# A change to a kernel

A Trainium2 kernel in raw Bass. Each change is traced through the code before it is run; then its result is given, and at the end why.

## The inputs

From the reference program:

~~~python
kernel_name = 'mk_audio_tower_d1_tok_audfeat256_r4_4c1b69'
~~~

The reference program's inputs, by name, type and shape:

~~~text
x: float32 [8, 4, 375]
L0_tok_W1: float32 [64, 4]
L0_tok_b1: float32 [64]
L0_tok_W2: float32 [64, 64]
L0_tok_b2: float32 [64]
L0_tok_W3: float32 [64, 4]
L0_tok_b3: float32 [64]
L0_tok_W4: float32 [64, 64]
L0_tok_b4: float32 [64]
L0_attn_edge_index: int32 [2, 16384]
L0_attn_edge_attr: float32 [16384, 3]
L0_attn_Wq: float32 [64, 64]
L0_attn_bq: float32 [64]
L0_attn_Wk: float32 [64, 64]
L0_attn_bk: float32 [64]
L0_attn_Wv: float32 [64, 64]
L0_attn_bv: float32 [64]
L0_attn_Wo: float32 [64, 64]
L0_attn_bo: float32 [64]
L0_attn_We: float32 [3, 8]
L0_attn_be: float32 [8]
L0_ffn_W_gat: float32 [64, 16]
L0_ffn_att_src: float32 [4, 4]
L0_ffn_att_dst: float32 [4, 4]
L0_ffn_b_gat: float32 [16]
L0_ffn_ln_gamma: float32 [16]
L0_ffn_ln_beta: float32 [16]
L0_ffn_W1: float32 [4, 64, 128]
L0_ffn_b1: float32 [4, 128]
L0_ffn_W2: float32 [4, 128, 64]
L0_ffn_b2: float32 [4, 64]
L0_ffn_edge_index: int32 [2, 262144]
~~~

## The kernel

This version passes the check below. Parts that the changes do not touch are left out, as marked.

~~~python
from contextlib import ExitStack
import numpy as np
import concourse.bass as bass
from concourse import mybir
F32 = mybir.dt.float32
F16 = mybir.dt.float16
BF16 = mybir.dt.bfloat16
I32 = mybir.dt.int32
ALU = mybir.AluOpType
ACT = mybir.ActivationFunctionType
AX = mybir.AxisListType.X
MAX_ALL = bass.bass_isa.ReduceOp.max
B, DIN, L, D = 8, 4, 375, 64
STEPS = 8
H, HD = 8, 8
M = B * L
P = 125
KT = L // P
NT = M // P
GH, EX = 4, 4
GF = GH * EX
# ... lines 22 to 24 left out
E_GAT = 262144
JG = E_GAT // 128
LAST = M - 1
EPS = 1e-5
# ... lines 29 to 34 stand in the diff
SKIP = float(P * SLOTS + 72000)
GROUP = 64
PART, KEEP = 128, 48
NPART = JG // PART
# ... lines 39 to 49 left out
def constants():
# ... lines 51 to 53 left out
    q_ones = np.zeros((128, 1), np.float32)
    for h in range(H):
        pair, base = h // 2, 64 * (h % 2)
        for c, (qp, kp) in enumerate(zip(Q_PART, K_PART)):
            for d in range(HD):
                sel[h * HD + d, 0, qp, pair, base + c * HD + d] = 1
                sel[64 + h * HD + d, 1, kp, pair, base + c * HD + d] = 1
        for part in range(3):
            q_ones[base + BIAS_ROW + part] = 1
# ... lines 63 to 68 left out
    scale = np.ones((128, 1), np.float32)
    scale[:64] = HD ** -0.5
# ... lines 71 to 80 left out
def graph_transformer_block(nc, x, w_step, w_in, w_mix, w_c,
# ... lines 82 to 86 left out
    with ctx:
        def sb(name, shape, dt=F32):
            return ctx.enter_context(nc.sbuf_tensor(name, shape, dt))
        def sem(name):
            return ctx.enter_context(nc.semaphore(name))
# ... lines 92 to 96 left out
        ps = ctx.enter_context(nc.psum_tensor("ps", [128, 8, 512], F32))
# ... lines 98 to 112 left out
        q_ones = sb("q_ones", [128, 1])
        fold = sb("fold", [128, NT])
        kbias = sb("kbias", [128, 4, L], BF16)
        eye = sb("eye", [128, 128])
        eyeb = sb("eyeb", [128, 128], BF16)
        iota = sb("iota", [128, 512])
        qk_scale = sb("qk_scale", [128, 1])
# ... lines 120 to 127 left out
        def view(first, at, shape, dt=F32):
# ... lines 129 to 136 left out
        xn = sb("xn", [128, NT, D])
        sq = sb("sq", [128, NT, D])
        stat = sb("stat", [128, 4, NT])
        xT = add_in[0:D + 1, :, :].rearrange("p b l -> p (b l)")
        probs = view(0, 0, [2, KT, L])
        vv = view(2, 0, [2, KT, 32 * H])
        qst = view(3, 0, [2, 4, L], BF16)
        kst = view(3, L * 4, [2, 4, L], BF16)
        qk32 = view(5, 0, [L])
# ... lines 146 to 148 left out
        xb = view(5, 6 * L, [2, L])[0:D + 1]
        onT = view(5, 8 * L, [L])[0:D + 1]
        on = view(5, 9 * L, [KT, D])
# ... lines 152 to 154 left out
        maxT = sb("maxT", [3 * H // 2, 2, L], BF16)
# ... lines 156 to 165 left out
        bias = sb("bias", [128, KT, H])
        bparts = sb("bparts", [128, KT, H, 3], BF16)
# ... lines 168 to 180 left out
        lane_tmp = sb("lane_tmp", [128, 4, CAP])
        slot_i = sb("slot_i", [128, CAP], I32)
        own_tab = sb("own_tab", [128, SLOTS])
        own_list = sb("own_list", [128, CAP])
# ... lines 185 to 197 left out
        flags = sb("flags", [128, 5])
# ... lines 199 to 238 left out
        vec = sem("vec")
# ... lines 240 to 243 left out
        h_ready = sem("h_ready")
        slots_ready = sem("slots_ready")
        scattered = sem("scattered")
        table_in = sem("table_in")
# ... lines 248 to 262 left out
        bparts_ready = sem("bparts_ready")
        biasT_done = sem("biasT_done")
        biasT_ready = sem("biasT_ready")
        centred = sem("centred")
        squared = sem("squared")
        var_ready = sem("var_ready")
        std_ready = sem("std_ready")
        xn_ready = sem("xn_ready")
        xT_done = sem("xT_done")
# ... lines 272 to 277 stand in the diff
        score_full = sem("score_full")
        scoreT_full = sem("scoreT_full")
        max_done = sem("max_done")
# ... lines 281 to 284 left out
        maxT_ready = sem("maxT_ready")
# ... lines 286 to 288 left out
        kbias_ready = sem("kbias_ready")
# ... lines 290 to 295 left out
        lists_ready = sem("lists_ready")
# ... lines 297 to 307 left out
        flags_ready = sem("flags_ready")
# ... lines 309 to 320 left out
        g_res_out = sem("g_res_out")
        g_ends_in = sem("g_ends_in")
        ones_set = sem("ones_set")
# ... lines 324 to 330 stand in the diff
                self.eng, self.own, self.n = eng, own, 0
            def did(self, ins):
                ins.then_inc(self.own, 1)
                self.n += 1
            def settle(self):
                self.eng.wait_ge(self.own, self.n)
# ... lines 337 to 348 left out
        FIRST = [("qk", 0, 0), ("q0", 0, 0), ("k0", 0, 0), ("q1", 0, 0), ("k1", 0, 0), ("score", 0, 0), ("q2", 0, 0),
# ... lines 350 to 353 left out
        ASIDE = [[("qk", 2), ("max1", 0)], [("norm1", -1), ("q0", 2)], [("k0", 2), ("onT", -1)], [("q1", 2), ("v", 1)],
                 [("k1", 2), ("out", -1)], [("q2", 2), ("norm0", 0)], [("k2", 2), ("max0", 1)], [("q3", 2), ("k3", 2)]]
        NOT_SHARED = ("score", "exp", "pv", "hist", "owner6", "owner7")
        def order(ahead, extra, behind=1):
# ... lines 358 to 371 left out
            if not ahead:
                seq += [("norm1", 0, 0), ("onT", 0, 0), ("out", 0, 0)]
            return [step for step in seq if -behind <= step[2] <= ahead]
        def shared(seq):
            return sum(kind not in NOT_SHARED for kind, _, _ in seq)
        N_FIRST, N_ZERO, N_TURN = shared(FIRST), shared(order(2, "hist", 0)), shared(order(2, "hist"))
# ... lines 378 to 383 stand in the diff
                for par in (1, 0):
                    b = 2 * i + (2 - par)
                    body(b, par, (b - 1) * N_TURN + (N_FIRST + N_ZERO), 2, "hist")
            body(B - 3, 1, N_SIX - N_TURN, 2, "hist")
            body(B - 2, 0, N_SIX, 1, "owner6")
            body(B - 1, 1, N_SEVEN, 0, "owner7")
        @block.sync
        def _(sp):
# ... lines 392 to 397 left out
            sp.dma_start(last_edges.rearrange("(p l) a -> p (l a)", p=P), own_tab[0:P, 0:KT * 128]).then_inc(last_zeroed, 16)
            sp.dma_start(exchange.rearrange("(p s) a -> p (s a)", p=P), own_tab[0:P, :]).then_inc(exchange_zeroed, 16)
            for a, b_ in ((wmix[:, :], w_mix), (wc[:, :], w_c)):
                sp.dma_start(a, b_).then_inc(mix_in, 16)
            for a, b_ in ((sel[:, :, :, :, :], c_sel), (ext[:, :, :], c_ext), (q_ones[:, :], c_q_ones), (fold[:, :], c_fold),
                          (eyeb[:, :], c_eyeb), (qk_scale[:, :], c_scale), (hot[:, :, :], c_hot)):
# ... lines 404 to 416 left out
            with sp.Fori(0, B // 2) as i:
                for par in range(2):
                    for g, done in enumerate((max0_in, max1_in)):
                        sp.wait_ge(maxT_ready, 4 * i + 2 * par + g + 1)
                        for r in range(2):
                            for w in range(2):
                                to, at = 64 * w + MAX_ROW, 6 * w + 3 * r
                                sp.dma_start(qst[to:to + 3, par, 2 * g + r, :], maxT[at:at + 3, g, :]).then_inc(done, 16)
# ... lines 425 to 430 left out
            def group_in(i):
                take(sp, g_next, 1)
                for k, a in enumerate((gat_src, gat_dst)):
                    flat = a.rearrange("(o p) j -> o (p j)", o=1)
                    sp.dma_start(raw_i[:, k, :], flat[:, bass.ds(i * GROUP, GROUP)].to_broadcast([128, GROUP])).then_inc(g_raw_in, 16)
# ... lines 436 to 442 left out
        def _(pool):
            pool.memset(xaug[:, :, :], 1.0).then_inc(zeros_set, 1)
            pool.wait_ge(zeros_set, 1)
            pool.memset(own_tab[:, :], 0.0).then_inc(zeros_set, 1)
# ... lines 447 to 461 left out
            pool.sem_inc(last_written, 1)
            def gather_attributes():
                pool.wait_ge(last_ready, 1)
                for k in range(KT):
                    pool.indirect_dma_start(
                        out=attr[0:P, k, :], out_offset=None, in_=att_attr,
                        in_offset=bass.IndirectOffsetOnAxis(ap=last_i[0:P, k:k + 1], axis=0)).then_inc(attr_in, 16)
            pool.wait_ge(slots_ready, 1)
            pool.wait_ge(exchange_zeroed, 16)
            for c in range(CAP):
                if c == ATTR_AT:
                    gather_attributes()
                pool.indirect_dma_start(
                    out=exchange, out_offset=bass.IndirectOffsetOnAxis(ap=slot_i[:, c:c + 1], axis=0),
                    in_=lane_list[:, c:c + 1], in_offset=None,
                    bounds_check=P * SLOTS - 1, oob_is_err=False).then_inc(scattered, 16)
            pool.wait_ge(scattered, 16 * CAP)
            pool.dma_start(own_tab[0:P, :], exchange.rearrange("(p s) a -> p (s a)", p=P)).then_inc(table_in, 16)
            def gather_rows(n, done):
                for c in range(n):
                    pool.indirect_dma_start(
                        out=got[0:P, c, :], out_offset=None, in_=node_rows,
                        in_offset=bass.IndirectOffsetOnAxis(ap=src_idx[0:P, c:c + 1], axis=0)).then_inc(done, 16)
            def gather_ends(done):
                for t in range(NT):
                    pool.indirect_dma_start(
                        out=ends[0:P, t, :], out_offset=None, in_=edge_rows,
                        in_offset=bass.IndirectOffsetOnAxis(ap=end_idx[0:P, t:t + 1], axis=0)).then_inc(done, 16)
            pool.wait_ge(lists_ready, 1)
# ... lines 491 to 494 left out
            def landed(done, n, tell):
# ... lines 496 to 498 left out
                pool.sem_inc(tell, 1)
# ... lines 500 to 508 left out
        def _(pe):
            pe.wait_ge(tok_in, 64)
            for b in range(B):
                pe.matmul(ps[:, b, 0:L], win[0:6, :], xaug[0:6, b, :], start=True, stop=True).then_inc(tok_sum, 1)
            pe.wait_ge(state_zeroed, 1)
            with pe.Fori(1, STEPS) as r:
                for b in range(B):
                    pe.wait_ge(tok_state, (r - 1) * (2 * B) + 2 * (b + 1))
# ... lines 517 to 519 left out
            pe.wait_ge(tok_state, STEPS * 2 * B)
            for t in range(NT):
                b, k = divmod(t, KT)
                bank, col = divmod(t, 8)
                o = ps[0:P, bank, col * D:(col + 1) * D]
                pe.matmul(o, state[:, b, 1 + k * P:1 + (k + 1) * P], wmix[:, :], start=True, stop=False)
# ... lines 526 to 536 stand in the diff
                    for k in range(KT):
# ... lines 538 to 554 stand in the diff
                elif kind == "v":
                    for k in range(KT):
                        mm = pe.matmul(misc[0:P, (HD + 1) * H * k:(HD + 1) * H * (k + 1)],
                                       xb[:, par, k * P:(k + 1) * P], wv[:, :], start=True, stop=True)
                elif kind[0] in "qk" and len(kind) == 2:
                    side, pair = "qk".index(kind[0]), int(kind[1])
                    if kind == "q0":
                        pe.wait_ge(parts_ready, b + 1)
                    for part_ in range(3):
                        mm = pe.matmul(misc[:, 0:L], sel[:, side, part_, pair, :], parts[:, part_, :],
                                       start=(part_ == 0), stop=(part_ == 2))
                elif kind in ("max0", "max1"):
                    g = int(kind[3])
                    pe.wait_ge(negmax_ready, 2 * b + g + 1)
                    for k in range(KT):
                        mm = pe.matmul(misc[0:3 * H // 2, k * P:(k + 1) * P],
                                       nparts[0:P, g, k, :, :, :].rearrange("p w r c -> p (w r c)"),
                                       eyeb[0:P, 0:P], start=True, stop=True)
                elif kind in ("norm0", "norm1"):
                    g = int(kind[4])
                    pe.wait_ge(oT_ready, 2 * b + g + 2)
                    for k in range(KT):
                        mm = pe.matmul(misc[0:P, k * 128:(k + 1) * 128], oT[:, g, k * P:(k + 1) * P], eye[:, :],
                                       start=True, stop=True)
                elif kind == "onT":
                    for k in range(KT):
                        mm = pe.matmul(misc[0:D, k * P:(k + 1) * P], on[0:P, k, :], eye[0:P, 0:P],
                                       start=True, stop=True)
                elif kind == "out":
                    for k in range(KT):
# ... lines 585 to 592 stand in the diff
                    mm = pe.matmul(ps[0:P, t, 0:L], qst[base:base + 64, par, pair, t * P:(t + 1) * P],
                                   kst[base:base + 64, par, pair, :], start=True, stop=True)
                mm.then_inc(score_full, 1)
# ... lines 596 to 609 stand in the diff
                    if kind == "score":
                        pe.wait_ge(max_done, (b + 1) * H + k)
                        if extra == "hist":
# ... lines 613 to 617 left out
                        elif extra == "owner6" and k == 0:
                            pe.matmul(ps[0:P, 2, 384:384 + NT], clampT[:, 0:P], fold[:, :], start=True, stop=True)
                        scores(b + 1, 1 - par, k)
                    elif kind == "exp":
# ... lines 622 to 624 left out
                        for t in range(KT):
                            mm = pe.matmul(ps[0:P, 3 + t, 0:L], kst[base:base + 64, par, pair, t * P:(t + 1) * P],
                                           qst[base:base + 64, par, pair, :], start=True, stop=True)
                        mm.then_inc(scoreT_full, 1)
                    elif kind in ("hist", "owner6", "owner7"):
                        pass
                    elif kind == "pv":
# ... lines 632 to 634 left out
                        for t in range(KT):
                            mm = pe.matmul(ps[q0:q0 + 32, 6, 0:L], vv[0:P, par, t, 32 * k:32 * k + 32],
                                           probs[0:P, k % 2, t, :], start=(t == 0), stop=(t == KT - 1))
                        mm.then_inc(pv_done, 1)
                    else:
                        pass_through(kind, (par + off) % 2, n, b + off)
                        n = n + 1
            turns(pe, turn)
            pe.wait_ge(attn_added, B)
            turn_xn(2)
            pe.wait_ge(xT_ready, 16)
            for t in range(NT):
                mm = pe.matmul(ps[0:P, 7, t * GF:(t + 1) * GF], xT[0:D, t * P:(t + 1) * P], wgat[:, :],
                               start=True, stop=True)
            mm.then_inc(gat_done, 1)
            pe.sem_inc(y_full, EX)
            def hidden(b, e):
                pe.matmul(ps[:, e, 0:L], w1s[:, e, :], xT[:, bass.ds(b * L, L)], start=True, stop=True).then_inc(hid_full, 1)
            def outputs(b, e):
                pe.wait_ge(y_copied, b * EX + e + 1)
                for k in range(KT):
                    mm = pe.matmul(ps[0:P, 4 + e, k * D:(k + 1) * D], hid[:, e, k * P:(k + 1) * P], w2s[:, e, :],
                                   start=True, stop=True)
                mm.then_inc(y_full, 1)
# ... lines 659 to 666 left out
            for e in range(EX):
                pe.wait_ge(hid_ready, (B - 1) * EX + e + 1)
                outputs(B - 1, e)
            pe.wait_ge(flags_ready, 1)
            pe.wait_ge(hid_ready, B * EX)
            pe.matmul(ps[0:1, 0, 0:128], flags[:, 3:4], eye[:, :], start=True, stop=True).then_inc(flags_done, 1)
        @block.scalar
        def _(act):
# ... lines 675 to 680 left out
            for b in range(B):
                act.wait_ge(tok_sum, b + 1)
                own.did(act.activation(add_in[:, b, :], ps[:, b, 0:L], ACT.Copy))
# ... lines 684 to 686 left out
            with act.Fori(1, STEPS) as r:
                for b in range(B):
                    act.wait_ge(tok_sum, r * B + b + 1)
# ... lines 690 to 692 left out
            for k in range(3):
                act.activation(h[0:P, 8 * k:8 * k + 8, :].rearrange("p t d -> p (t d)"), ps[0:P, k, :], ACT.Relu).then_inc(h_ready, 1)
            def norm_part(n):
                act.wait_ge(centred, n)
                act.activation(sq[0:P, :, :], xn[0:P, :, :], ACT.Square).then_inc(squared, 1)
                act.wait_ge(var_ready, n)
                act.activation(stat[0:P, 3, :], stat[0:P, 2, :], ACT.Sqrt).then_inc(std_ready, 1)
                for b in range(B):
                    act.wait_ge(xT_done, (n - 1) * B + b + 1)
# ... lines 702 to 726 stand in the diff
            for kind, k, off in FIRST:
# ... lines 728 to 734 stand in the diff
                    if kind == "exp":
                        if k == 0 and ahead == 2:
                            batch_in(b + 2, par)
# ... lines 738 to 740 left out
                    elif kind == "pv":
                        if k % 4 == 3:
                            act.wait_ge(pv_done, b * H + k + 3)
                            act.activation(oT[:, k // 4, :], ps[:, 6, 0:L], ACT.Copy).then_inc(oT_ready, 1)
                    elif kind not in NOT_SHARED:
                        passed(kind, (par + off) % 2, n, b + off)
                        n = n + 1
            act.sem_inc(exp_done, 2)
            act.sem_inc(pv_done, 2)
            act.sem_inc(oT_ready, 1)
            turns(act, turn)
            norm_part(2)
            with act.Fori(0, B) as b:
# ... lines 754 to 768 left out
            act.wait_ge(centred, 3)
            act.activation(gsq[0:P, :, :], gnum[0:P, :, :], ACT.Square).then_inc(squared, 1)
            act.wait_ge(var_ready, 3)
            act.activation(stat[0:P, 3, :], stat[0:P, 2, :], ACT.Sqrt).then_inc(std_ready, 1)
            exponentials(3, gate[0:P, :, :], gate[0:P, :, :])
        @block.vector
        def _(v):
            own = Own(v, vec)
            did, settle = own.did, own.settle
            def bc(ap, axis, shape):
                return ap.unsqueeze(axis).to_broadcast(shape)
# ... lines 780 to 797 left out
            v.sem_inc(tgt_listed, 1)
# ... lines 799 to 834 left out
            v.tensor_reduce(more_top[0:1, 0:1], more_row[0:1, :], AX, ALU.max).then_inc(more_own, 1)
# ... lines 836 to 838 left out
            for r in range(KEEP // 8):
                best = [kept[:, 8 * (NPART * r + g):8 * (NPART * r + g + 1)] for g in range(NPART)]
# ... lines 841 to 847 left out
            did(v.tensor_reduce(flags[:, 4:5], f_key, AX, ALU.max))
# ... lines 849 to 856 left out
            for c in range(0, CAP, 8):
                did(v.max(lane_list[:, c:c + 8], kept_real))
                settle()
                did(v.match_replace(kept_real, lane_list[:, c:c + 8], kept_real, -1.0))
                settle()
            did(v.tensor_reduce(flags[:, 0:1], kept_real, AX, ALU.max))
# ... lines 863 to 868 left out
            lane_own, same, rank, slot = (lane_tmp[:, k, :] for k in range(4))
# ... lines 870 to 876 left out
            did(v.scalar_tensor_tensor(out=slot, in0=lane_own, scalar=float(SLOTS), in1=rank, op0=ALU.mult, op1=ALU.add))
# ... lines 878 to 882 left out
            did(v.tensor_scalar(lane_own, rank, float(RANKS), None, ALU.is_ge))
            settle()
            did(v.tensor_tensor(slot, slot, same, ALU.mult))
# ... lines 886 to 891 stand in the diff
            did(v.tensor_tensor(tile_h[:, 0:KEPT], no_count, code_i, ALU.add))
            settle()
            did(v.tensor_scalar(code_i, kept_i, SRC_BITS + TILE_BITS, None, ALU.logical_shift_right))
# ... lines 895 to 897 left out
            def hot_block(i, par):
                v.tensor_tensor(hot_own[:, par, 0:P, :], bc(own_h[:, bass.ds(i * 16, 16)], 1, [128, P, 16]),
                                hot[:, 0:P, :], ALU.is_equal)
                v.tensor_tensor(hot_tile[:, par, :, :], bc(tile_h[:, bass.ds(i * 16, 16)], 1, [128, 32, 16]),
                                hot[:, 0:32, :], ALU.is_equal).then_inc(hot_ready, 1)
            hot_block(0, 0)
            hot_block(1, 1)
            v.wait_ge(last_in, 16)
            did(v.tensor_reduce(lastf[0:P, 0, :], last[0:P, :, :], AX, ALU.max))
# ... lines 907 to 912 stand in the diff
                for i in range(3):
                    did(v.scalar_tensor_tensor(out=bias[0:P, k, :], in0=we[0:P, i, :], scalar=attr[0:P, k, i:i + 1],
                                               in1=we[0:P, 3, :] if i == 0 else bias[0:P, k, :],
                                               op0=ALU.mult, op1=ALU.add))
                    settle()
                did(v.tensor_scalar(bias[0:P, k, :], bias[0:P, k, :], lastf[0:P, 1, k:k + 1], None, ALU.mult))
            settle()
            def three_parts(out_parts, value, left, last_sem):
                did(v.tensor_copy(out_parts(0), value))
                settle()
                did(v.tensor_tensor(left, value, out_parts(0), ALU.subtract))
# ... lines 924 to 926 left out
                v.tensor_tensor(out_parts(2), left, out_parts(1), ALU.subtract).then_inc(last_sem, 1)
            three_parts(lambda c: bparts[0:P, :, :, c], bias[0:P, :, :], nrest[0:P, :, :], bparts_ready)
            v.wait_ge(biasT_done, 1)
# ... lines 930 to 942 stand in the diff
                settle()
                did(v.tensor_copy(own_int[0:P, :], own_list[0:P, :]))
                did(v.tensor_scalar(keep[0:P, :], own_list[0:P, :], 0.0, None, ALU.is_le))
                settle()
                did(v.tensor_scalar(own_tmp_i[0:P, 0, :], own_int[0:P, :], SRC_BITS, 2 ** TILE_BITS - 1,
                                    ALU.logical_shift_right, ALU.bitwise_and))
                did(v.tensor_scalar(own_tmp_i[0:P, 1, :], own_int[0:P, :], 2 ** SRC_BITS - 1, None, ALU.bitwise_and))
                settle()
                did(v.scalar_tensor_tensor(out=seg[0:P, :], in0=keep[0:P, :], scalar=-64.0, in1=own_tmp_i[0:P, 0, :],
# ... lines 952 to 964 stand in the diff
                settle()
                did(v.tensor_tensor(has_real[0:P, 0:NT - 1], endf[0:P, 0, 0:NT - 1], endf[0:P, 0, 1:NT], ALU.is_gt))
# ... lines 967 to 1008 stand in the diff
                v.wait_ge(cut, 3 * b + 2)
# ... lines 1010 to 1022 stand in the diff
                    part_ = [nparts[0:P, g, :, :, :, c] for c in range(3)]
                    top, left = (a[0:P, :, 4 * g:4 * g + 4].rearrange("p k (r w) -> p k w r", w=2) for a in (negmax, nrest))
                    done = 3 * (2 * b + g)
                    v.tensor_copy(part_[0], top).then_inc(ncut, 1)
                    v.wait_ge(ncut, done + 1)
                    v.tensor_tensor(left, top, part_[0], ALU.subtract).then_inc(ncut, 1)
                    v.wait_ge(ncut, done + 2)
                    v.tensor_copy(part_[1], left).then_inc(ncut, 1)
# ... lines 1031 to 1053 stand in the diff
            n = 0
            for kind, k, off in FIRST:
# ... lines 1056 to 1062 stand in the diff
                    if kind == "score":
                        v.wait_ge(score_full, (b + 1) * H + k + 1)
                        if extra == "hist":
                            v.tensor_tensor(clampT[:, 0:P], ps[:, 2, 384:384 + P], clampT[:, 0:P], ALU.add).then_inc(hist_added, 1)
                        elif extra == "owner6" and k == 0:
                            did(v.tensor_copy(clamped[0:P, :], ps[0:P, 2, 384:384 + NT]))
                        maxima(b + 1, k)
                        if extra == "hist":
                            v.wait_ge(hist_added, b * H + k + 1)
# ... lines 1072 to 1080 stand in the diff
            turns(v, turn)
            v.wait_ge(misc_free, N_SHARED)
            v.sem_inc(attn_added, B)
            normalise(2, h[0:P, :, :], xn[0:P, :, :], D, sq[0:P, :, :]).then_inc(xn_ready, 1)
# ... lines 1085 to 1090 left out
            did(v.tensor_tensor(gprod[0:P, :, :], hg, bc(vecs[0:P, 0, :], 1, r16), ALU.mult))
            settle()
            did(v.tensor_reduce(tab[0:P, :, GF:GF + GH], by_head(gprod[0:P, :, :]), AX, ALU.add))
            settle()
            did(v.tensor_tensor(gprod[0:P, :, :], hg, bc(vecs[0:P, 1, :], 1, r16), ALU.mult))
            v.sem_inc(tab_ready, 1)
            settle()
            did(v.tensor_reduce(adst[0:P, :, :], by_head(gprod[0:P, :, :]), AX, ALU.add))
            settle()
            wide3 = wide[0:P, :].rearrange("p (c t) -> p c t", t=NT)
            def target_scores():
                for g in range(GH):
                    did(v.tensor_tensor(wide3, member[0:P, :, :], bc(adst[0:P, :, g], 1, [P, CAP, NT]), ALU.mult))
                    settle()
                    did(v.tensor_reduce(adst_e[0:P, :, g], wide3, AX, ALU.add))
                    settle()
            target_scores()
            v.sem_inc(y_copied, EX)
            with v.Fori(0, B) as b:
                for e in range(EX):
                    v.wait_ge(y_full, b * EX + e + EX + 1)
                    v.tensor_tensor(yexp[0:P, bass.ds(b * KT, KT), e, :],
                                    ps[0:P, 4 + e, 0:KT * D].rearrange("p (k d) -> p k d", k=KT),
                                    bc(b2s[0:P, e, :], 1, [P, KT, D]), ALU.add).then_inc(y_copied, 1)
# ... lines 1115 to 1140 left out
            def ask_exp():
                v.sem_inc(exp_in, 1)
# ... lines 1143 to 1145 left out
            v.sem_inc(res_ready, 1)
# ... lines 1147 to 1164 left out
            v.tensor_reduce(flag_row[0:1, 0:1], ps[0:1, 0, 0:128], AX, ALU.max).then_inc(over_own, 1)
# ... lines 1166 to 1169 left out
            def ask_group_exp():
                settle()
                v.sem_inc(g_exp_in, 1)
                take(v, g_exp_out, 1)
            r4 = [P, NT, GH]
            def group_sums(i):
                v.sem_clear(vec)
                own.n = 0
                v.sem_inc(g_next, 1)
                take(v, g_raw_in, 32)
                raw = [lane_tmp[0:P, k, 0:GROUP] for k in range(4)]
                key, tmp = own_tab[0:P, 0:GROUP], own_tab[0:P, GROUP:2 * GROUP]
# ... lines 1182 to 1186 left out
                did(v.tensor_tensor(key, key, tmp, ALU.subtract))
# ... lines 1188 to 1195 left out
                did(v.memset(own_list[0:P, :], 0.0))
# ... lines 1197 to 1203 left out
                did(v.tensor_tensor(hits, bc(tmp, 1, [P, NT, GROUP]), bc(iota[0:P, 1:NT + 1], 2, [P, NT, GROUP]), ALU.is_equal))
                settle()
                did(v.tensor_reduce(stat[0:P, 0, :], hits, AX, ALU.add))
                settle()
                did(v.tensor_tensor(clamped[0:P, :], clamped[0:P, :], stat[0:P, 0, :], ALU.add))
                settle()
                for c in range(0, GROUP, 8):
                    did(v.max(own_list[0:P, c:c + 8], key))
# ... lines 1212 to 1218 stand in the diff
                target_scores()
                take(v, g_rows_in, 1)
                edge_sums(ask_group_exp)
                v.sem_inc(g_res, 1)
# ... lines 1223 to 1226 left out
                did(v.tensor_tensor(g_real, ends[0:P, :, 0:GH], bc(endf[0:P, 1, :], 2, r4), ALU.add))
# ... lines 1228 to 1230 left out
                did(v.tensor_tensor(wts[0:P, 0, :, :], acc[0:P, :, 0:GH], g_max, ALU.subtract))
                did(v.tensor_tensor(wts[0:P, 1, :, :], g_real, g_max, ALU.subtract))
# ... lines 1233 to 1235 left out
                did(v.tensor_tensor(wts[0:P, 1, :, :], wts[0:P, 1, :, :], bc(has_real[0:P, :], 2, r4), ALU.mult))
                settle()
                for part_, k in ((acc, 0), (ends, 1)):
                    did(v.tensor_tensor(part_[0:P, :, GH:2 * GH], part_[0:P, :, GH:2 * GH], wts[0:P, k, :, :], ALU.mult))
                    did(v.tensor_tensor(by_head(part_[0:P, :, 2 * GH:RES]), by_head(part_[0:P, :, 2 * GH:RES]),
                                        bc(wts[0:P, k, :, :], 3, [P, NT, GH, EX]), ALU.mult))
# ... lines 1242 to 1247 left out
            with v.If(over > 0):
# ... lines 1249 to 1255 left out
                v.sem_clear(vec)
# ... lines 1257 to 1262 left out
                v.sem_inc(vec, counted - own.n)
# ... lines 1264 to 1273 left out
            v.sem_inc(exp_in, 1)
# ... lines 1275 to 1310 left out
            first = lower[0:P, :].rearrange("p (e j) -> p e j", e=EX).unsqueeze(1).to_broadcast(ree)
# ... lines 1312 to 1318 left out
            v.tensor_tensor(gate[0:P, :, :], sc, bc(stat[0:P, 0, :], 2, [P, NT, EX]), ALU.subtract).then_inc(exp_in, 1)
# ... lines 1320 to 1335 left out
            v.wait_ge(y_copied, B * EX + EX)
# ... lines 1337 to 1339 left out
            for e in range(EX):
                ins = v.tensor_tensor(h[0:P, :, :], h[0:P, :, :], yexp[0:P, :, e, :], ALU.add)
# ... lines 1342 to 1344 left out
                else:
                    ins.then_inc(out_ready, 1)
# ... lines 1347 to 1398 left out
~~~

## The check

Each version is built for the chip and then run in the instruction-level simulator with its race detector on. The run must end, and the outputs must be finite and agree with the reference within bounds. A version can fail by a data race, a semaphore race, a deadlock, NaN or inf, wrong values, a read of memory that it has not written, or a refusal by the build. The simulator fills memory that was never written with NaN and refuses most reads of bytes that still belong to an earlier tile. The race detector takes semaphore waits and drains, with what follows from them, as order. Queue order serves between TensorE's matmuls and transposes, except in the row-tile case below; on another engine it does not order a compute instruction's write after an earlier compute instruction's read, whatever the distance. It also counts as data races, when nothing orders them, two engines on one PSUM bank and 32-partition quadrant, reads included; two matmuls from different row tiles of one tiling mode into one bank and quadrant; and two Pool instructions in which different Q7 cores both read or both write the same 16 partitions, the cores being counted from each operand's start partition. A wait on an engine's compute instruction covers its earlier compute instructions. Most reads of SBUF or PSUM bytes last written under another tensor's name are refused, padding included.

## Change 1, to the kernel above

~~~diff
--- before.py
+++ after.py
@@ -29,6 +29,7 @@
 NEG = -1e30
 MAGIC = 12582912.0
 CAP = 104
+OWN_PARTS, OWN_KEEP = 4, 40
 RANKS = 8
 SLOTS = 128 * RANKS
 SRC_BITS, TILE_BITS = 12, 5
@@ -272,6 +273,7 @@
         xT_ready = sem("xT_ready")
         misc_full = sem("misc_full")
         misc_free = sem("misc_free")
+        first_free = sem("first_free")
         xb_ready = sem("xb_ready")
         qk32_ready = sem("qk32_ready")
         parts_ready = sem("parts_ready")
@@ -324,7 +326,6 @@
         cut = sem("cut")
         ncut = sem("ncut")
         rden_ready = sem("rden_ready")
-        onT_one = sem("onT_one")
         block = ctx.enter_context(nc.Block())
         class Own:
             def __init__(self, eng, own):
@@ -378,6 +379,8 @@
         N_SIX = N_FIRST + N_ZERO + (B - 3) * N_TURN
         N_SEVEN = N_SIX + shared(order(1, "owner6"))
         N_SHARED = N_SEVEN + shared(order(0, "owner7"))
+        def first_free_of(n):
+            return (misc_free if n % 2 else first_free), n // 2 + 1
         def turns(eng, body):
             body(0, 0, N_FIRST, 2, "hist", 0)
             with eng.Fori(0, B // 2 - 2) as i:
@@ -526,11 +529,6 @@
                 mm = pe.matmul(o, xaug[0:7, b, k * P:(k + 1) * P], wc[:, :], start=False, stop=True)
             mm.then_inc(mix_done, 1)
             pe.wait_ge(consts_in, 16 * N_CONSTS)
-            pe.wait_ge(bparts_ready, 1)
-            for k in range(KT):
-                mm = pe.matmul(ps[0:3 * H, 7, k * P:(k + 1) * P], bparts[0:P, k, :, :].rearrange("p h c -> p (h c)"),
-                               eyeb[0:P, 0:P], start=True, stop=True)
-            mm.then_inc(biasT_done, 1)
             def turn_xn(n):
                 pe.wait_ge(xn_ready, n)
                 for b in range(B):
@@ -538,17 +536,26 @@
                         mm = pe.matmul(ps[0:D, b, k * P:(k + 1) * P], xn[0:P, b * KT + k, :], eye[0:P, 0:P],
                                        start=True, stop=True)
                     mm.then_inc(xT_done, 1)
+            pe.wait_ge(h_ready, 3)
+            turn_xn(1)
+            pe.wait_ge(xT_ready, B)
+            pe.wait_ge(bparts_ready, 1)
+            for k in range(KT):
+                mm = pe.matmul(ps[0:3 * H, 7, k * P:(k + 1) * P], bparts[0:P, k, :, :].rearrange("p h c -> p (h c)"),
+                               eyeb[0:P, 0:P], start=True, stop=True)
+            mm.then_inc(biasT_done, 1)
             pe.wait_ge(biasT_ready, 1)
             for r in range(4):
                 mm = pe.matmul(ps[:, 3 + r, 0:L], ext[:, r, :], biasT[:, :], start=True, stop=True)
             mm.then_inc(kbias_done, 1)
-            pe.wait_ge(h_ready, 3)
-            pe.wait_ge(kbias_ready, 1)
-            turn_xn(1)
             pe.wait_ge(weights_in, 16 * N_WEIGHTS)
-            misc = ps[:, 7, :]
-            def pass_through(kind, par, n, b=None):
-                pe.wait_ge(misc_free, n)
+            def pass_through(kind, par, n, b=None, bank=7):
+                misc = ps[:, bank, :]
+                if isinstance(n, int) and n < N_FIRST:
+                    if n > 1:
+                        pe.wait_ge(*first_free_of(n - 2))
+                else:
+                    pe.wait_ge(misc_free, n)
                 if kind == "qk":
                     pe.wait_ge(xb_ready, b + 1)
                     mm = pe.matmul(misc[:, 0:L], wqk[:, :], xb[:, par, :], start=True, stop=True)
@@ -585,8 +592,8 @@
                         mm = pe.matmul(misc[0:P, k * D:(k + 1) * D], onT[:, k * P:(k + 1) * P], wo[:, :],
                                        start=True, stop=True)
                 mm.then_inc(misc_full, 1)
-            pe.wait_ge(xT_ready, 8)
-            pe.wait_ge(onT_one, 1)
+            pe.wait_ge(kbias_ready, 1)
+            pe.wait_ge(ones_set, 1)
             def scores(c, par, k):
                 base, pair = 64 * (k % 2), k // 2
                 for t in range(KT):
@@ -596,14 +603,17 @@
             n = 0
             for kind, k, off in FIRST:
                 if kind == "score":
-                    pe.wait_ge(misc_free, n)
+                    for m in (n - 2, n - 1):
+                        pe.wait_ge(*first_free_of(m))
                     if k:
                         pe.wait_ge(max_done, k)
                     scores(0, 0, k)
                 else:
-                    pass_through(kind, off, n, off)
+                    pass_through(kind, off, n, off, 6 + n % 2)
                     n += 1
-            pe.wait_ge(misc_free, N_FIRST)
+            for m in (N_FIRST - 2, N_FIRST - 1):
+                pe.wait_ge(*first_free_of(m))
+            pe.sem_inc(misc_free, (N_FIRST + 1) // 2)
             def turn(b, par, n, ahead, extra, behind=1):
                 for kind, k, off in order(ahead, extra, behind):
                     base, pair, q0 = 64 * (k % 2), k // 2, 32 * (k % 4)
@@ -702,25 +712,25 @@
                     act.activation(xT[0:D, b * L:(b + 1) * L], ps[0:D, b, 0:L], ACT.Copy).then_inc(xT_ready, 1)
             norm_part(1)
             def batch_in(b, par):
-                act.activation(xb[:, par, :], xT[:, bass.ds(b * L, L)], ACT.Copy).then_inc(xb_ready, 1)
-            def passed(kind, par, n, b, first=False):
+                act.activation(xb[0:D, par, :], xT[0:D, bass.ds(b * L, L)], ACT.Copy).then_inc(xb_ready, 1)
+            def passed(kind, par, n, b, first=False, bank=7, free=misc_free):
                 if kind == "qk":
                     act.wait_ge(misc_full, n + 1)
                     if not first:
                         act.wait_ge(parts_ready, b)
-                    act.activation(qk32[:, :], ps[:, 7, 0:L], ACT.Copy, scale=qk_scale[:, 0:1]).then_inc(misc_free, 1)
+                    act.activation(qk32[:, :], ps[:, bank, 0:L], ACT.Copy, scale=qk_scale[:, 0:1]).then_inc(free, 1)
                 elif kind == "v":
                     act.wait_ge(misc_full, n + 1)
                     act.activation(vv[0:P, par, :, :].rearrange("p k (h c) -> p k h c", h=H)[:, :, :, 0:HD + 1],
-                                   ps[0:P, 7, 0:KT * (HD + 1) * H].rearrange("p (k h c) -> p k h c", k=KT, h=H),
-                                   ACT.Copy).then_inc(misc_free, 1)
+                                   ps[0:P, bank, 0:KT * (HD + 1) * H].rearrange("p (k h c) -> p k h c", k=KT, h=H),
+                                   ACT.Copy).then_inc(free, 1)
                 elif kind in ("q0", "q1", "q2", "q3"):
                     act.wait_ge(misc_full, n + 1)
-                    act.activation(qst[:, par, int(kind[1]), :], ps[:, 7, 0:L], ACT.Identity,
-                                   bias=q_ones[:, 0:1]).then_inc(misc_free, 1)
+                    act.activation(qst[:, par, int(kind[1]), :], ps[:, bank, 0:L], ACT.Identity,
+                                   bias=q_ones[:, 0:1]).then_inc(free, 1)
                 elif kind == "onT":
                     act.wait_ge(misc_full, n + 1)
-                    act.activation(onT[0:D, :], ps[0:D, 7, 0:L], ACT.Copy).then_inc(misc_free, 1)
+                    act.activation(onT[0:D, :], ps[0:D, bank, 0:L], ACT.Copy).then_inc(free, 1)
             act.wait_ge(xT_ready, B)
             act.wait_ge(ones_set, 1)
             n = 0
@@ -728,7 +738,7 @@
                 if kind == "qk":
                     batch_in(off, off)
                 if kind not in NOT_SHARED:
-                    passed(kind, off, n, off, first=(off == 0))
+                    passed(kind, off, n, off, first=(off == 0), bank=6 + n % 2, free=first_free_of(n)[0])
                     n += 1
             def turn(b, par, n, ahead, extra, behind=1):
                 for kind, k, off in order(ahead, extra, behind):
@@ -886,6 +896,8 @@
             did(v.scalar_tensor_tensor(out=lane_own, in0=lane_list[:, :], scalar=0.0, in1=lane_own, op0=ALU.is_gt, op1=ALU.mult))
             settle()
             did(v.tensor_reduce(flags[:, 1:2], lane_own, AX, ALU.max))
+            settle()
+            did(v.tensor_tensor(flags[:, 4:5], flags[:, 4:5], flags[:, 1:2], ALU.max))
             v.tensor_scalar(slot_i[:, :], slot, SKIP, None, ALU.add).then_inc(slots_ready, 1)
             did(v.tensor_scalar(code_i, kept_i, SRC_BITS, 2 ** TILE_BITS - 1, ALU.logical_shift_right, ALU.bitwise_and))
             settle()
@@ -907,6 +919,27 @@
             settle()
             did(v.tensor_scalar(lastf[0:P, 1, :], lastf[0:P, 0, :], 0.0, None, ALU.is_gt))
             v.tensor_scalar(last_i[0:P, :], lastf[0:P, 0, :], -1.0, 0.0, ALU.add, ALU.max).then_inc(last_ready, 1)
+            v.memset(vv[:, :, :, :], 0.0)
+            v.memset(xb[D:D + 1, :, :], 1.0)
+            v.memset(onT[D:D + 1, :], 1.0).then_inc(ones_set, 1)
+            def normalise(n, x_, c_, width, mean_row):
+                r3 = [P, NT, width]
+                did(v.tensor_reduce(stat[0:P, 0, :], x_, AX, ALU.add))
+                settle()
+                did(v.tensor_scalar(stat[0:P, 1, :], stat[0:P, 0, :], 1.0 / width, None, ALU.mult))
+                settle()
+                v.tensor_tensor(c_, x_, bc(stat[0:P, 1, :], 2, r3), ALU.subtract).then_inc(centred, 1)
+                v.wait_ge(squared, n)
+                did(v.tensor_reduce(stat[0:P, 0, :], mean_row, AX, ALU.add))
+                settle()
+                v.tensor_scalar(stat[0:P, 2, :], stat[0:P, 0, :], 1.0 / width, EPS, ALU.mult, ALU.add).then_inc(var_ready, 1)
+                v.wait_ge(std_ready, n)
+                did(v.reciprocal(stat[0:P, 1, :], stat[0:P, 3, :]))
+                settle()
+                ins = v.tensor_tensor(c_, c_, bc(stat[0:P, 1, :], 2, r3), ALU.mult)
+                return ins
+            v.wait_ge(h_ready, 3)
+            normalise(1, h[0:P, :, :], xn[0:P, :, :], D, sq[0:P, :, :]).then_inc(xn_ready, 1)
             v.wait_ge(attr_in, 16 * KT)
             v.wait_ge(weights_in, 16 * N_WEIGHTS)
             for k in range(KT):
@@ -930,13 +963,23 @@
             v.tensor_copy(biasT[0:3 * H, :], ps[0:3 * H, 7, 0:L]).then_inc(biasT_ready, 1)
             v.wait_ge(kbias_done, 1)
             v.tensor_copy(kbias[:, :, :], ps[:, 3:7, 0:L]).then_inc(kbias_ready, 1)
-            v.memset(vv[:, :, :, :], 0.0)
             v.wait_ge(mix_done, 1)
-            v.memset(xT[D:D + 1, :], 1.0).then_inc(ones_set, 1)
+            v.memset(xT[D:D + 1, :], 1.0)
+            quarter = SLOTS // OWN_PARTS
+            quarters = [own_tab[0:P, q * quarter:(q + 1) * quarter] for q in range(OWN_PARTS)]
+            own_some = lane_tmp[:, :, :].rearrange("p a b -> p (a b)")[0:P, 0:OWN_PARTS * OWN_KEEP]
+            def quarter_round(r):
+                best = [own_some[:, q * OWN_KEEP + 8 * r:q * OWN_KEEP + 8 * r + 8] for q in range(OWN_PARTS)]
+                for q in range(OWN_PARTS):
+                    did(v.max(best[q], quarters[q]))
+                settle()
+                for q in range(OWN_PARTS):
+                    did(v.match_replace(quarters[q], best[q], quarters[q], -1.0))
+                settle()
             def owner_round(c):
-                did(v.max(own_list[0:P, c:c + 8], own_tab[0:P, :]))
-                settle()
-                did(v.match_replace(own_tab[0:P, :], own_list[0:P, c:c + 8], own_tab[0:P, :], -1.0))
+                did(v.max(own_list[0:P, c:c + 8], own_some))
+                settle()
+                did(v.match_replace(own_some, own_list[0:P, c:c + 8], own_some, -1.0))
                 settle()
             def decode(ready):
                 did(v.tensor_scalar(own_list[0:P, :], own_list[0:P, :], 0.0, None, ALU.max))
@@ -952,13 +995,16 @@
                                            op0=ALU.mult, op1=ALU.add))
                 did(v.tensor_scalar(src_idx[0:P, :], own_tmp_i[0:P, 1, :], -1.0, 0.0, ALU.add, ALU.max))
                 settle()
+                yield
                 did(v.memset(keep[0:P, 0:1], 0.0))
                 did(v.tensor_tensor(keep[0:P, 1:CAP], seg[0:P, 1:CAP], seg[0:P, 0:CAP - 1], ALU.is_equal))
                 did(v.tensor_tensor(member[0:P, :, :], bc(seg[0:P, :], 2, [P, CAP, NT]),
                                     bc(iota[0:P, 0:NT], 1, [P, CAP, NT]), ALU.is_equal))
+                yield
                 did(v.tensor_tensor(at_least[0:P, :, :], bc(seg[0:P, :], 1, [P, NT, CAP]),
                                     bc(iota[0:P, 0:NT], 2, [P, NT, CAP]), ALU.is_ge))
                 settle()
+                yield
                 did(v.tensor_scalar(keep[0:P, :], keep[0:P, :], -1.0, -NEG, ALU.add, ALU.mult))
                 did(v.tensor_reduce(endf[0:P, 0, :], at_least[0:P, :, :], AX, ALU.add))
                 did(v.tensor_scalar(own_row[0:P, :], part[0:P, :], float(CAP) / RANKS, None, ALU.mult))
@@ -967,42 +1013,30 @@
                 did(v.tensor_scalar(has_real[0:P, NT - 1:NT], endf[0:P, 0, NT - 1:NT], 0.0, None, ALU.is_gt))
                 did(v.tensor_scalar(endf[0:P, 1, :], endf[0:P, 0, :], -1.0, 0.0, ALU.add, ALU.max))
                 settle()
+                yield
                 v.tensor_scalar(end_idx[0:P, :], endf[0:P, 1, :], own_row[0:P, 0:1], None, ALU.add).then_inc(ready, 1)
-            def owner_step(n):
-                if n == 0:
-                    v.wait_ge(table_in, 16)
-                if n < CAP // 8:
-                    owner_round(8 * n)
-                elif n == CAP // 8:
-                    did(v.tensor_reduce(flags[0:P, 2:3], own_tab[0:P, :], AX, ALU.max))
-                    settle()
-                    did(v.tensor_reduce(flags[:, 3:4], flags[:, 0:3], AX, ALU.max))
-                    settle()
-                    did(v.tensor_tensor(flags[:, 3:4], flags[:, 3:4], flags[:, 4:5], ALU.max))
-                    settle()
-                    v.sem_inc(flags_ready, 1)
-                    decode(lists_ready)
-            def normalise(n, x_, c_, width, mean_row):
-                r3 = [P, NT, width]
-                did(v.tensor_reduce(stat[0:P, 0, :], x_, AX, ALU.add))
-                settle()
-                did(v.tensor_scalar(stat[0:P, 1, :], stat[0:P, 0, :], 1.0 / width, None, ALU.mult))
-                settle()
-                v.tensor_tensor(c_, x_, bc(stat[0:P, 1, :], 2, r3), ALU.subtract).then_inc(centred, 1)
-                v.wait_ge(squared, n)
-                did(v.tensor_reduce(stat[0:P, 0, :], mean_row, AX, ALU.add))
-                settle()
-                v.tensor_scalar(stat[0:P, 2, :], stat[0:P, 0, :], 1.0 / width, EPS, ALU.mult, ALU.add).then_inc(var_ready, 1)
-                v.wait_ge(std_ready, n)
-                did(v.reciprocal(stat[0:P, 1, :], stat[0:P, 3, :]))
-                settle()
-                ins = v.tensor_tensor(c_, c_, bc(stat[0:P, 1, :], 2, r3), ALU.mult)
-                return ins
-            v.wait_ge(h_ready, 3)
-            normalise(1, h[0:P, :, :], xn[0:P, :, :], D, sq[0:P, :, :]).then_inc(xn_ready, 1)
-            v.memset(onT[D:D + 1, :], 1.0).then_inc(onT_one, 1)
-            def make_parts(b, n):
-                v.wait_ge(misc_free, n + 1)
+            def owner_steps():
+                v.wait_ge(table_in, 16)
+                for r in range(OWN_KEEP // 8):
+                    quarter_round(r)
+                    yield
+                did(v.tensor_reduce(flags[0:P, 1:2], own_tab[0:P, :], AX, ALU.max))
+                for c in range(0, CAP, 8):
+                    owner_round(c)
+                    if c % 40 == 32:
+                        yield
+                did(v.tensor_reduce(flags[0:P, 2:3], own_some, AX, ALU.max))
+                settle()
+                did(v.tensor_reduce(flags[:, 3:4], flags[:, 0:3], AX, ALU.max))
+                settle()
+                did(v.tensor_tensor(flags[:, 3:4], flags[:, 3:4], flags[:, 4:5], ALU.max))
+                settle()
+                v.sem_inc(flags_ready, 1)
+                yield
+                yield from decode(lists_ready)
+            owner_work = owner_steps()
+            def make_parts(b, written):
+                v.wait_ge(*written)
                 v.tensor_copy(parts[:, 0, :], qk32[:, :]).then_inc(cut, 1)
                 v.wait_ge(cut, 3 * b + 1)
                 v.tensor_tensor(rest[:, :], qk32[:, :], parts[:, 0, :], ALU.subtract).then_inc(cut, 1)
@@ -1010,13 +1044,13 @@
                 v.tensor_copy(parts[:, 1, :], rest[:, :]).then_inc(cut, 1)
                 v.wait_ge(cut, 3 * b + 3)
                 v.tensor_tensor(parts[:, 2, :], rest[:, :], parts[:, 1, :], ALU.subtract).then_inc(parts_ready, 1)
-            def passed(kind, par, n, b):
+            def passed(kind, par, n, b, bank=7, free=misc_free):
                 if kind == "qk":
-                    make_parts(b, n)
+                    make_parts(b, first_free_of(n) if isinstance(n, int) and n < N_FIRST else (misc_free, n + 1))
                 elif kind in ("k0", "k1", "k2", "k3"):
                     v.wait_ge(misc_full, n + 1)
-                    v.tensor_tensor(kst[:, par, int(kind[1]), :], ps[:, 7, 0:L], kbias[:, int(kind[1]), :],
-                                    ALU.add).then_inc(misc_free, 1)
+                    v.tensor_tensor(kst[:, par, int(kind[1]), :], ps[:, bank, 0:L], kbias[:, int(kind[1]), :],
+                                    ALU.add).then_inc(free, 1)
                 elif kind in ("max0", "max1"):
                     g = int(kind[3])
                     v.wait_ge(max_done, b * H + 4 * g + 4)
@@ -1031,23 +1065,23 @@
                     v.wait_ge(ncut, done + 3)
                     v.tensor_tensor(part_[2], left, part_[1], ALU.subtract).then_inc(negmax_ready, 1)
                     v.wait_ge(misc_full, n + 1)
-                    v.tensor_copy(maxT[:, g, :], ps[0:3 * H // 2, 7, 0:L]).then_inc(maxT_ready, 1)
+                    v.tensor_copy(maxT[:, g, :], ps[0:3 * H // 2, bank, 0:L]).then_inc(maxT_ready, 1)
                     v.wait_ge(maxT_ready, 2 * b + g + 1)
-                    v.sem_inc(misc_free, 1)
+                    v.sem_inc(free, 1)
                 elif kind in ("norm0", "norm1"):
                     g = int(kind[4])
                     v.wait_ge(misc_full, n + 1)
-                    turned = ps[0:P, 7, 0:KT * 128].rearrange("p (k q c) -> p k q c", k=KT, q=4)
+                    turned = ps[0:P, bank, 0:KT * 128].rearrange("p (k q c) -> p k q c", k=KT, q=4)
                     v.reciprocal(rden[0:P, :, :], turned[:, :, :, HD]).then_inc(rden_ready, 1)
                     v.wait_ge(rden_ready, 2 * b + g + 1)
                     v.tensor_tensor(on[0:P, :, g * 32:(g + 1) * 32].rearrange("p k (q d) -> p k q d", q=4),
                                     turned[:, :, :, 0:HD], bc(rden[0:P, :, :], 3, [P, KT, 4, HD]),
-                                    ALU.mult).then_inc(misc_free, 1)
+                                    ALU.mult).then_inc(free, 1)
                 elif kind == "out":
                     v.wait_ge(misc_full, n + 1)
                     rows = h[0:P, bass.ds(b * KT, KT), :]
-                    v.tensor_tensor(rows, ps[0:P, 7, 0:KT * D].rearrange("p (k d) -> p k d", k=KT), rows,
-                                    ALU.add).then_inc(misc_free, 1)
+                    v.tensor_tensor(rows, ps[0:P, bank, 0:KT * D].rearrange("p (k d) -> p k d", k=KT), rows,
+                                    ALU.add).then_inc(free, 1)
             def maxima(c, k):
                 v.wait_ge(score_full, c * H + k + 1)
                 v.tensor_reduce(negmax[0:P, :, k], ps[0:P, 0:3, 0:L], AX, ALU.max, negate=True).then_inc(max_done, 1)
@@ -1056,7 +1090,7 @@
                 if kind == "score":
                     maxima(0, k)
                 else:
-                    passed(kind, off, n, off)
+                    passed(kind, off, n, off, 6 + n % 2, first_free_of(n)[0])
                     n += 1
             def turn(b, par, n, ahead, extra, behind=1):
                 for kind, k, off in order(ahead, extra, behind):
@@ -1072,9 +1106,9 @@
                     elif kind == "hist":
                         hot_block(b * H + k + 2, k % 2)
                     elif kind == "owner6":
-                        owner_step(k)
+                        next(owner_work, None)
                     elif kind == "owner7":
-                        owner_step(H + k)
+                        next(owner_work, None)
                     elif kind not in NOT_SHARED:
                         passed(kind, (par + off) % 2, n, b + off)
                         n = n + 1
@@ -1212,7 +1246,8 @@
                     settle()
                     did(v.match_replace(key, own_list[0:P, c:c + 8], key, -1.0))
                     settle()
-                decode(vec)
+                for _ in decode(vec):
+                    pass
                 own.n += 1
                 settle()
                 v.sem_inc(g_lists, 1)
~~~

### Trace

1. Hunks in order.
- `OWN_PARTS, OWN_KEEP = 4, 40`: constants for the owner lists.
- Semaphore `first_free` added, `onT_one` removed.
- `first_free_of(n)`: odd n gives `misc_free`, even n `first_free`, value n // 2 + 1.
- PE: `turn_xn(1)` moves ahead of the bias matmuls (banks 7, then 3..6). `pass_through` takes a bank. FIRST alternates banks 6 and 7, then adds (N_FIRST + 1) // 2 to `misc_free`.
- ACT: `batch_in` copies rows 0:D only; `passed` takes bank and free semaphore.
- DVE: `flags[:, 4:5]` absorbs `flags[:, 1:2]`. Memsets of `vv`, `xb` row D, `onT` row D and `normalise(1)` move up. `own_some` lies in `lane_tmp`, `decode` becomes a generator, and owner work runs by `next`.
- The group path drains `decode(vec)`.

2. PSUM in the new PE order. The mix matmuls use banks 0..2, and `turn_xn(1)` writes banks 0..7. It follows `pe.wait_ge(h_ready, 3)`, so the Relu reads of banks 0..2 are over. Banks 3..7 held token sums, and `pe.wait_ge(tok_state, STEPS * 2 * B)` stands before the mix. The bias transpose into bank 7 and the `ext` matmuls into 3..6 follow `pe.wait_ge(xT_ready, B)`, which ends all eight ACT reads. Is bank 6 still being read when FIRST n=0 writes it? DVE reads `ps[:, 3:7, 0:L]` and increments `kbias_ready`; PE waits on that before FIRST. The earlier `biasT` copy out of bank 7 is covered by the same wait.

3. Could the new order deadlock? DVE waits `h_ready`, which needs only the mix and ACT. It then signals `centred`; ACT answers with `squared`, DVE with `var_ready`, ACT with `std_ready`, DVE with `xn_ready`. PE transposes and ACT raises `xT_ready` to 8. Meanwhile DVE builds `bias` and signals `bparts_ready`. PE answers with `biasT_done`, DVE with `biasT_ready`, PE with `kbias_done`, DVE with `kbias_ready`. Pool's attribute gather needs `last_ready` and `slots_ready`, both issued before the new `h_ready` wait. No cycle appears.

4. Semaphore values in FIRST. n=0 (qk, bank 6) is released by ACT as first_free=1. n=1 (q0, bank 7) gives misc_free=1. n=2 (k0) waits first_free>=1, and DVE releases it to 2. n=3 waits misc_free>=1 and gives 2. n=4 waits first_free>=2. Can two releases on one semaphore swap? Release n+2 needs matmul n+2, which waited for release n, so each value has one possible source even when ACT and DVE alternate. The first score stands at n=5 and waits m=3 (misc_free 2) and m=4 (first_free 3), which with the chain covers n=0..4, so `qst` and `kst` pair 0 are written.

5. End of FIRST. Odd releases number N_FIRST // 2; adding (N_FIRST + 1) // 2 gives exactly N_FIRST for either parity. The `sem_inc` follows the waits for the last two releases. In turn 0, n=N_FIRST is an int but not below N_FIRST, so PE waits `misc_free` >= N_FIRST. `make_parts` waits for n+1, above anything the sum reaches without that step's own release. In the Fori, n is a loop expression and takes the `misc_free` branch. The final `v.wait_ge(misc_free, N_SHARED)` still adds up.

6. Does two-deep buffering expose `parts` or `qk32`? For batch 1's qk, ACT waits `misc_full` n+1, so every earlier PE matmul reading `parts` is complete, and waits `parts_ready` >= 1 before writing `qk32`. DVE rewrites `parts` only after that release. Thus the dropped `misc_free` n wait is not needed here. Turn `pv` writes bank 6 only after PE's waits for both last releases. ACT on one bank and DVE on the other are different banks, so no collision.

7. The ones rows. The `xb` row D memset, the `vv` memset and the `onT` row D memset precede `ones_set` on DVE; a wait on the last covers the others. PE and ACT both wait for it before FIRST. `batch_in` now leaves row D alone, so it stays 1.0 for all batches. `xT[D:D + 1, :]` has no increment of its own, but its first reader is the `hidden` matmul, after `xn_ready` 2, a later DVE instruction. That memset stays behind `mix_done`.

8. Do the moved memsets hit live bytes? `view` and its backing tensor are left out. The offsets (first = 0, 2, 3, 5, ends up to about 3,570 words) look like a slab of per-edge arrays, but this is not printed. Other tensors read by the mix (`state`, `xaug`) are used by name, and nothing printed places them under the view. The memsets follow many settled DVE steps and `last_in`. This stays a residual risk.

9. `own_some` is `lane_tmp` words 0..159, inside 4 * 104 = 416. `slot`, whose last reader signals only `slots_ready`, holds words 312..415, so it is untouched. `lane_own` (0..103) and `same` (104..207) were last read by `did` instructions, settled later. Four quarters of 256 give 5 * 8 = 40 each, so all 160 words are written before `owner_round` reads them. Max and match_replace are separated by `settle()` both ways.

10. Values. The 104 largest of 160 equal the 104 largest of the table unless a quarter holds over 40 real entries. Then `flags[0:P, 1:2]` is positive and the fallback runs. The lane flag formerly there was folded into column 4 after a settle. Rows 125..127 of column 1 keep it, harmlessly. Empty slots are zeros, eight replaced each round, and the maximum stays nonnegative. The column 1 reduce is settled before columns 0:3 are read.

11. Generator length: 5 quarter calls, then segments ending at c=32, c=72 and `flags_ready` (8 calls), then five from `decode`: 13 in all. The old code needed n=0..13, so both turns supply at least 14. The last call is `owner7` k=4, and `lists_ready` is raised. The owner turns are outside the Fori, so `own.n` counts match. `yield` after the member write has no settle, but the next instruction does not read `member`; one follows it. Whether decode scratch shares bytes with turn 7 buffers lies in omitted lines.

12. `for _ in decode(vec): pass` executes all of it, and the last increment goes to `vec` with `own.n += 1` as before. `normalise` is defined before its first use, and new operands are SBUF or single-bank PSUM on DVE and ACT, starting at partition 0 or 64.

13. Weighing: nothing certain was found. The riskiest new access is FIRST's use of bank 6, closed by `pe.wait_ge(kbias_ready, 1)` and the waits on the last two releases. The residual risk is the earlier memsets into omitted views and the spread decode. The forecast is a pass.

Verdict before the run: it passes the check (chance of passing: 79 in 100).

### Result

The version passed the check.

## Why change 1 passed

A near version failed with a semaphore race:

~~~text
SemaphoreRace: DVE (I-4656) increments semaphore 144:misc_free from 2 to 3 and is not ordered after PE (I-1744)'s wait for it >= 2, which can be met by Activation (I-3721) (incremented it to 2) and also by this update: on hardware the wait may pass after either.
~~~

From that version to this one (the hunks that bear on the fault; 2 others are left out):

~~~diff
--- before.py
+++ after.py
@@ -274,4 +274,5 @@
         misc_full = sem("misc_full")
         misc_free = sem("misc_free")
+        first_free = sem("first_free")
         xb_ready = sem("xb_ready")
         qk32_ready = sem("qk32_ready")
@@ -379,4 +380,6 @@
         N_SEVEN = N_SIX + shared(order(1, "owner6"))
         N_SHARED = N_SEVEN + shared(order(0, "owner7"))
+        def first_free_of(n):
+            return (misc_free if n % 2 else first_free), n // 2 + 1
         def turns(eng, body):
             body(0, 0, N_FIRST, 2, "hist", 0)
@@ -551,5 +554,5 @@
                 if isinstance(n, int) and n < N_FIRST:
                     if n > 1:
-                        pe.wait_ge(misc_free, n - 1)
+                        pe.wait_ge(*first_free_of(n - 2))
                 else:
                     pe.wait_ge(misc_free, n)
@@ -601,5 +604,6 @@
             for kind, k, off in FIRST:
                 if kind == "score":
-                    pe.wait_ge(misc_free, n)
+                    for m in (n - 2, n - 1):
+                        pe.wait_ge(*first_free_of(m))
                     if k:
                         pe.wait_ge(max_done, k)
@@ -608,5 +612,7 @@
                     pass_through(kind, off, n, off, 6 + n % 2)
                     n += 1
-            pe.wait_ge(misc_free, N_FIRST)
+            for m in (N_FIRST - 2, N_FIRST - 1):
+                pe.wait_ge(*first_free_of(m))
+            pe.sem_inc(misc_free, (N_FIRST + 1) // 2)
             def turn(b, par, n, ahead, extra, behind=1):
                 for kind, k, off in order(ahead, extra, behind):
@@ -708,22 +714,22 @@
             def batch_in(b, par):
                 act.activation(xb[0:D, par, :], xT[0:D, bass.ds(b * L, L)], ACT.Copy).then_inc(xb_ready, 1)
-            def passed(kind, par, n, b, first=False, bank=7):
+            def passed(kind, par, n, b, first=False, bank=7, free=misc_free):
                 if kind == "qk":
                     act.wait_ge(misc_full, n + 1)
                     if not first:
                         act.wait_ge(parts_ready, b)
-                    act.activation(qk32[:, :], ps[:, bank, 0:L], ACT.Copy, scale=qk_scale[:, 0:1]).then_inc(misc_free, 1)
+                    act.activation(qk32[:, :], ps[:, bank, 0:L], ACT.Copy, scale=qk_scale[:, 0:1]).then_inc(free, 1)
                 elif kind == "v":
                     act.wait_ge(misc_full, n + 1)
                     act.activation(vv[0:P, par, :, :].rearrange("p k (h c) -> p k h c", h=H)[:, :, :, 0:HD + 1],
                                    ps[0:P, bank, 0:KT * (HD + 1) * H].rearrange("p (k h c) -> p k h c", k=KT, h=H),
-                                   ACT.Copy).then_inc(misc_free, 1)
+                                   ACT.Copy).then_inc(free, 1)
                 elif kind in ("q0", "q1", "q2", "q3"):
                     act.wait_ge(misc_full, n + 1)
                     act.activation(qst[:, par, int(kind[1]), :], ps[:, bank, 0:L], ACT.Identity,
-                                   bias=q_ones[:, 0:1]).then_inc(misc_free, 1)
+                                   bias=q_ones[:, 0:1]).then_inc(free, 1)
                 elif kind == "onT":
                     act.wait_ge(misc_full, n + 1)
-                    act.activation(onT[0:D, :], ps[0:D, bank, 0:L], ACT.Copy).then_inc(misc_free, 1)
+                    act.activation(onT[0:D, :], ps[0:D, bank, 0:L], ACT.Copy).then_inc(free, 1)
             act.wait_ge(xT_ready, B)
             act.wait_ge(ones_set, 1)
@@ -733,5 +739,5 @@
                     batch_in(off, off)
                 if kind not in NOT_SHARED:
-                    passed(kind, off, n, off, first=(off == 0), bank=6 + n % 2)
+                    passed(kind, off, n, off, first=(off == 0), bank=6 + n % 2, free=first_free_of(n)[0])
                     n += 1
             def turn(b, par, n, ahead, extra, behind=1):
@@ -1030,6 +1036,6 @@
                 yield from decode(lists_ready)
             owner_work = owner_steps()
-            def make_parts(b, n):
-                v.wait_ge(misc_free, n + 1)
+            def make_parts(b, written):
+                v.wait_ge(*written)
                 v.tensor_copy(parts[:, 0, :], qk32[:, :]).then_inc(cut, 1)
                 v.wait_ge(cut, 3 * b + 1)
@@ -1039,11 +1045,11 @@
                 v.wait_ge(cut, 3 * b + 3)
                 v.tensor_tensor(parts[:, 2, :], rest[:, :], parts[:, 1, :], ALU.subtract).then_inc(parts_ready, 1)
-            def passed(kind, par, n, b, bank=7):
+            def passed(kind, par, n, b, bank=7, free=misc_free):
                 if kind == "qk":
-                    make_parts(b, n)
+                    make_parts(b, first_free_of(n) if isinstance(n, int) and n < N_FIRST else (misc_free, n + 1))
                 elif kind in ("k0", "k1", "k2", "k3"):
                     v.wait_ge(misc_full, n + 1)
                     v.tensor_tensor(kst[:, par, int(kind[1]), :], ps[:, bank, 0:L], kbias[:, int(kind[1]), :],
-                                    ALU.add).then_inc(misc_free, 1)
+                                    ALU.add).then_inc(free, 1)
                 elif kind in ("max0", "max1"):
                     g = int(kind[3])
@@ -1085,5 +1091,5 @@
                     maxima(0, k)
                 else:
-                    passed(kind, off, n, off, 6 + n % 2)
+                    passed(kind, off, n, off, 6 + n % 2, first_free_of(n)[0])
                     n += 1
             def turn(b, par, n, ahead, extra, behind=1):
~~~

The place most likely to break is FIRST, where matmul n+1 may start while the bank of n is still being read, and the releases come from ACT for `qk`, `q0`, `q1` but from DVE for `k0`, `k1`.

The near version counted all releases on `misc_free`, with `pe.wait_ge(misc_free, n - 1)`. For n=3 (`q1`, bank 7) that is >= 2, meant to be met by ACT's releases of n=0 and n=1. But matmul 2 waited only for >= 1, so DVE's release of `k0` (n=2) could stand in for ACT's of `q0` (n=1). PE might then overwrite bank 7 while ACT read it. The message names this pair: the DVE increment from 2 to 3 is not ordered after PE's wait for >= 2, met by Activation.

Here `first_free_of(n)` splits releases by parity, which is also by bank. n=3 waits `misc_free` >= 1, from n=1 alone. Release n+2 of a semaphore needs matmul n+2, which waited for release n, so no value has two possible sources. Before turn 0, PE waits for the last two releases, and `pe.sem_inc(misc_free, (N_FIRST + 1) // 2)` restores the total to N_FIRST.

The rule behind the checker's message: an increment that could also meet a wait must be ordered after it, or after the increments that the wait counted.

On a chip. No chip run of this version is shown, and a pass in the simulator leaves that open.

The trace in hindsight. The forecast was right. One slip, without effect on the outcome: step 1 counts the `xb` row D memset among those that move up, but the diff only adds it; before, `batch_in` copied that row from `xT`. Step 4 decides it: it asks whether two releases on one semaphore can swap and closes that with the chain release n, matmul n+2, release n+2; step 5 recounts the total to N_FIRST. The result settles, for the simulator, the doubts in steps 8 and 11 about the earlier memsets into `view` memory and the spread `decode` scratch. Both rested on left-out lines. Step 11's count of owner slots did not have to: the old `owner_step` needed n=0..13 as `k` and `H + k`, so the turns supply at least 8 and 6 slots, and 13 calls are needed.

To carry over. When a shared buffer becomes two deep and its releases come from two engines, check whether a later release can fill the count meant for an earlier one; a semaphore per bank, with each reuse waiting for that bank's previous release, closes it.
